# A change to a kernel

A Trainium2 kernel in raw Bass for eight cores. Each change is traced through the code before it is run; then its result is given, and at the end why.

## The inputs

From the reference program:

~~~python
kernel_name = 'mk_sandwich_d1_jaxref_1024_27425e'
def setup_inputs(seed: int = 0):
    np.random.seed(seed)
    _w = jnp.asarray
    def _L0_attn_setup():
        import jax, jax.numpy as jnp
        import numpy as np
        NUM_HEADS = 16
        WINDOW = 256
        def _sliding_window_attn(x, wq, wk, wv, wo):
            B, S, D = x.shape
            H, W = (NUM_HEADS, WINDOW)
            Dh = D // H
            nb = S // W
            def proj(w):
                y = (x @ w.T).reshape(B, nb, W, H, Dh)
                return y.transpose(0, 3, 1, 2, 4)
            q = proj(wq)
            k = proj(wk)
            v = proj(wv)
            zpad = jnp.zeros((B, H, 1, W, Dh), dtype=x.dtype)
            kpad = jnp.concatenate([zpad, k], axis=2)
            vpad = jnp.concatenate([zpad, v], axis=2)
            k2 = jnp.concatenate([kpad[:, :, :-1], kpad[:, :, 1:]], axis=3)
            v2 = jnp.concatenate([vpad[:, :, :-1], vpad[:, :, 1:]], axis=3)
            scores = jnp.einsum('bhjqd,bhjkd->bhjqk', q, k2) / jnp.sqrt(jnp.asarray(Dh, dtype=x.dtype))
            qi = jnp.arange(W)[:, None]
            ki = jnp.arange(2 * W)[None, :]
            band = (ki >= qi + 1) & (ki <= qi + W)
            kpos_ok = (jnp.arange(nb)[:, None, None] - 1) * W + ki[None] >= 0
            mask = band[None] & kpos_ok
            neg = jnp.finfo(scores.dtype).min
            scores = jnp.where(mask[None, None], scores, neg)
            attn = jax.nn.softmax(scores, axis=-1)
            out = jnp.einsum('bhjqk,bhjkd->bhjqd', attn, v2)
            out = out.transpose(0, 2, 3, 1, 4).reshape(B, S, D)
            return out @ wo.T
        key = jax.random.key(seed)
        k1, k2, k3, k4, k5 = jax.random.split(key, 5)
        B, S, D = (2, 4096, 1024)
        scale = 0.02
        return {'x': jax.random.normal(k1, (B, S, D), dtype=jnp.float32), 'wq': jax.random.normal(k2, (D, D), dtype=jnp.float32) * scale, 'wk': jax.random.normal(k3, (D, D), dtype=jnp.float32) * scale, 'wv': jax.random.normal(k4, (D, D), dtype=jnp.float32) * scale, 'wo': jax.random.normal(k5, (D, D), dtype=jnp.float32) * scale}
    _L0_attn_in = _L0_attn_setup()
    def _L0_ffn_setup():
        import jax, jax.numpy as jnp
        import numpy as np
        INPUT_SIZE = 1024
        OUTPUT_SIZE = 1024
        key = jax.random.key(seed)
        kx, kt, kp, ktn, kpn = jax.random.split(key, 5)
        x = jax.random.normal(kx, (8, 2048, INPUT_SIZE), dtype=jnp.float32)
        theta = jax.random.normal(kt, (INPUT_SIZE, OUTPUT_SIZE), dtype=jnp.float32) * 0.02
        phi = jax.random.normal(kp, (INPUT_SIZE, OUTPUT_SIZE), dtype=jnp.float32) * 0.02
        theta_noise = jax.random.normal(ktn, (INPUT_SIZE, OUTPUT_SIZE), dtype=jnp.float32) * 0.01
        phi_noise = jax.random.normal(kpn, (INPUT_SIZE, OUTPUT_SIZE), dtype=jnp.float32) * 0.01
        return {'x': x, 'theta': theta, 'phi': phi, 'theta_noise': theta_noise, 'phi_noise': phi_noise}
    _L0_ffn_in = _L0_ffn_setup()
    _d = {
        "L0_attn_x": _L0_attn_in["x"],
        "L0_attn_wq": _L0_attn_in["wq"],
        "L0_attn_wk": _L0_attn_in["wk"],
        "L0_attn_wv": _L0_attn_in["wv"],
        "L0_attn_wo": _L0_attn_in["wo"],
        "L0_ffn_theta": _L0_ffn_in["theta"],
        "L0_ffn_phi": _L0_ffn_in["phi"],
        "L0_ffn_theta_noise": _L0_ffn_in["theta_noise"],
        "L0_ffn_phi_noise": _L0_ffn_in["phi_noise"],
    }
    _x0 = _d["L0_attn_x"]
    _d["L0_attn_x"] = jax.random.normal(jax.random.fold_in(jax.random.key(seed), 1), (16, 2048, 1024), dtype=_x0.dtype)
    del _x0
    return _d
~~~

## The kernel

This version passes the check below. Parts that the changes do not touch are left out, as marked.

~~~python
import contextlib
import numpy as np
import concourse.bass as bass
import concourse.mybir as mybir
from concourse.bass_utils import run_bass_kernel_spmd
F32 = mybir.dt.float32
BF16 = mybir.dt.bfloat16
AF = mybir.ActivationFunctionType
ALU = mybir.AluOpType
AX = mybir.AxisListType
D = 1024
DH = 64
W = 256
KC = 8
HP = 8
NBLK = 8
SEQS = 2
NB = SEQS * NBLK
# ... lines 19 to 22 left out
LN_X, LN_O, LN_M = 24, 64, (104, 144)
K_, Q_, V_, O_ = range(4)
T1, T3, T2, T4 = range(4)
class Signal:
# ... lines 27 to 29 left out
    def tick(self, *key):
        self.value += 1
        self.counts[self.name, key] = self.value
        return self.sem, 1
    def land(self, *key):
        self.value += 16
        self.counts[self.name, key] = self.value
        return self.sem, 16
    def at(self, *key):
        return self, self.counts.get((self.name, key), 1) if self.draft else self.counts[self.name, key]
# ... lines 40 to 44 left out
    def wait_ge(self, *events):
        for signal, value in events:
            if value > self.past.get(signal.name, 0):
                self.past[signal.name] = value
                self.e.wait_ge(signal.sem, value)
def tiles(g, qs):
    return range(2 - qs, 3) if g % NBLK == 0 else range(3)
def work_order():
    out = []
    turn = {"d": 0, "s": 0, "banks": DB, "staged": True}
    later = []
# ... lines 56 to 60 left out
    def emit(stage, *a):
        if stage == "kq":
            g, m, which, half = a
            if half == 0:
                held["kq"] = dense_bank()
            out.append((stage, *a, held["kq"]))
        elif stage == "v":
            if a[2] == 0:
                held["v"] = (dense_bank(), dense_bank())
            out.append((stage, *a, held["v"]))
        elif stage == "o":
            g, tt, nh, third = a
            if third == 0:
# ... lines 74 to 80 stand in the diff
                held["f"] = dense_bank()
            out.append((stage, *a, held["f"]))
            if third == 2 and r == 1:
                root(b, tt, nh, nh == 1)
        elif stage == "scores":
            banks = [SB[(turn["s"] + e2) % 4] for e2 in range(2)]
            turn["s"] += 2
            out.append((stage, *a, banks))
        elif stage in ("p1", "p2", "p7"):
            out.append((stage, *a, dense_bank()))
            if stage == "p2" and a[1] == 1:
                root(a[0], 0, 0, False)
        else:
            out.append((stage, *a))
            if stage == "p5" and a[1] == 1:
                root(a[0], 1, 1, False)
            elif stage == "p4" and a[1] == 1:
                root(a[0], 1, 0, True)
            elif stage == "p3" and a[1] == 1:
                root(a[0], 0, 1, True)
# ... lines 101 to 111 left out
        for _ in range(min(n, len(steps))):
# ... lines 113 to 186 left out
    for g in range(NB):
        last = g == NB - 1
        for s in range(HP):
# ... lines 190 to 208 left out
            def nxt(stage, *a):
                if s < 7:
                    emit(stage, g, s + 1, *a)
                elif not last:
                    emit(stage, g + 1, 0, *a)
            def go(n):
                if later:
                    part(later.pop(0))
                run(dense, n)
            per = {4: [1, 1, 1, 1, 0], 5: [1, 1, 1, 1, 1], 6: [1, 1, 1, 1, 2],
                   7: [1, 2, 1, 1, 2]}.get(len(dense), [2, 2, 2, 2, 2])
            if len(dense) == 4 and s in (2, 3, 4, 5, 6):
                per = [1, 1, 1, 0, 1]
            nxt("scores", 0)
            go(per[0])
            nxt("scores", 1)
# ... lines 225 to 242 stand in the diff
                chunks = range((g - 1) * 16 // (NB - 2), min(g * 16 // (NB - 2), 16))
                for i in chunks:
                    later += trig_chunk(i)
                done = 5 if len(chunks) < 2 else 6
            if s == done:
                drain(later)
                emit("r_load", g)
            if s == (2 if last else done):
                later += x_norm(g + 2)
            if s == 7 and g == NB - 2:
# ... lines 253 to 255 left out
            if s == 6 and last:
                drain(later)
# ... lines 258 to 266 left out
    rows = rows_parts(2)
# ... lines 268 to 285 left out
    for b in range(2, NB):
        emit("res_load", b)
        rows = rows_parts(b + 1) if b + 1 < NB else []
# ... lines 289 to 294 left out
    drain(later)
    return out
def build(counts, draft):
    T = NB * W
    nc = bass.Bass("TRN2", target_bir_lowering=False, dynamic_dma_scratch_size=1024)
    x_d = nc.dram_tensor("x", [T, D], F32, kind="ExternalInput").ap()
    y_d = nc.dram_tensor("y", [T, D], F32, kind="ExternalOutput").ap()
    w_d = [nc.dram_tensor(n, [D, D], F32, kind="ExternalInput").ap() for n in ["wkT", "wqT", "wvT", "woT"]]
    tr_d = [[nc.dram_tensor(n, [D, D], F32, kind="ExternalInput").ap() for n in p]
# ... lines 304 to 307 left out
    x2_d = nc.dram_tensor("x2", [T, D], F32).ap()
    trig_d = nc.dram_tensor("trig", [2, 2, 128, KC * D], BF16).ap()
    sums_d = nc.dram_tensor("sums", [2, 2, 128, 8192], BF16).ap()
    with contextlib.ExitStack() as ctx:
        E = ctx.enter_context
        wreg = [E(nc.sbuf_tensor(f"wreg{i}", [128, 16384], BF16)) for i in range(4)]
        x_sb = E(nc.sbuf_tensor("x_sb", [128, 2048], F32))
        xth = E(nc.sbuf_tensor("xth", [128, 2048], BF16))
        xtl = E(nc.sbuf_tensor("xtl", [128, 2048], BF16))
# ... lines 317 to 327 stand in the diff
        cst = E(nc.sbuf_tensor("cst_s", [128, 8], F32))
        stats = E(nc.sbuf_tensor("stats", [128, 180], F32))
        bank = [E(nc.psum_tensor(f"pb{i}", [128, 512], F32)) for i in range(8)]
        def signal(name):
            return Signal(E(nc.semaphore(name)), name, counts, draft)
# ... lines 333 to 335 left out
        d_x, d_xt, d_trig, d_res, d_p = (signals(n, 2) for n in ["d_x", "d_xt", "d_trig", "d_res", "d_p"])
        d_y, d_sums = signals("d_y", 2), signals("d_sums", 2)
        d_wa, d_wb, d_turn = signals("d_wa", 6), signals("d_wb", 4), signals("d_turn", 4)
        pe_xt, pe_kq, pe_v, pe_o, pe_score, pe_av, pe_f, pe_prod = (
            signal(n) for n in ["pe_xt", "pe_kq", "pe_v", "pe_o", "pe_score", "pe_av", "pe_f", "pe_prod"])
        ve_own, ve_var, ve_xn, ve_xlo, ve_xtl, ve_wlo, ve_v, ve_top, ve_rec, ve_plo, ve_kq = (
            signal(n) for n in ["ve_own", "ve_var", "ve_xn", "ve_xlo", "ve_xtl", "ve_wlo", "ve_v", "ve_top", "ve_rec",
                                "ve_plo", "ve_kq"])
        ve_aolo, ve_on, ve_tsum, ve_quart, ve_tlo, ve_msum, ve_mn, ve_y, ve_sum, ve_low, ve_tot = (
            signal(n) for n in ["ve_aolo", "ve_on", "ve_tsum", "ve_quart", "ve_tlo", "ve_msum", "ve_mn", "ve_y",
                                "ve_sum", "ve_low", "ve_tot"])
        ac_xhi, ac_xth, ac_whi, ac_kq, ac_v, ac_exp, ac_mask, ac_aohi, ac_o, ac_sin, ac_thi, ac_sq, ac_root, ac_high, ac_keep = (
            signal(n) for n in ["ac_xhi", "ac_xth", "ac_whi", "ac_kq", "ac_v", "ac_exp", "ac_mask", "ac_aohi", "ac_o", "ac_sin",
                                "ac_thi", "ac_sq", "ac_root", "ac_high", "ac_keep"])
        po_rstd, po_prob, po_res, po_y, po_mn = (
            signal(n) for n in ["po_rstd", "po_prob", "po_res", "po_y", "po_mn"])
        order = work_order()
        def wh(r, kc, c0, n):
            return wreg[r][:, kc * 1024 + c0:kc * 1024 + c0 + n]
        def wl(r, kc, c0, n):
            return wreg[r][:, 8192 + kc * 1024 + c0:8192 + kc * 1024 + c0 + n]
# ... lines 357 to 371 stand in the diff
            return (kbf[:, h * 4096 + m * 512 + c0:h * 4096 + m * 512 + c0 + n] for h in range(2))
        def v_cols(g, tt, c0, n):
            return (vbf[:, (g % 2) * 4096 + h * 2048 + tt * 1024 + c0:
                        (g % 2) * 4096 + h * 2048 + tt * 1024 + c0 + n] for h in range(2))
        xts = [(xth[:], xtl[:]), (qbf[:, 0:2048], qbf[:, 2048:4096])]
# ... lines 377 to 379 left out
        def staged(which, c):
            if which == O_:
                return (r_sb[:], v_sb[:, 2048:4096])[c % 2], d_wa[4 + c % 2]
            st, ds = (f32w, d_wb) if which == Q_ else (f32o, d_wa)
            return st[:, c * 2048:(c + 1) * 2048], ds[c]
        def wo_stage(kc):
            h = kc % 2
            return staged(O_, kc // 2)[0][:, h * 1024:(h + 1) * 1024]
        res = [f32w[:, 0:2048], f32w[:, 2048:4096]]
        sq, mg = f32w[:, 4096:6144], f32w[:, 6144:8192]
# ... lines 390 to 396 stand in the diff
        ta, tb = r_sb[:, 0:1024], r_sb[:, 1024:2048]
        quarter = [x_sb[:, i * 512:(i + 1) * 512] for i in range(4)]
        srow = [r_sb[:, i * 512:(i + 1) * 512] for i in range(4)]
        slo = r_sb[:].bitcast(BF16)
        def tail(b):
            return b == NB - 1
# ... lines 403 to 406 left out
        def ao_bank(s):
            return bank[AB][:] if s == 1 else bank[AB][:, (s % 2) * 256:(s % 2) * 256 + 256]
        def sync_program(e):
            sp = Issuer(e)
            def x_load(n):
                if n == 1:
                    sp.wait_ge(pe_xt.at(0))
                elif 1 < n < NB + 2:
                    sp.wait_ge(d_xt[0].now())
                elif n == NB + 2:
                    sp.wait_ge(d_xt[1].now())
                if n >= NB:
                    sp.wait_ge(d_x2.now())
                src, blk = (x_d, n) if n < NB else (x2_d, n - NB)
                for tt in range(2):
                    r0 = blk * W + tt * 128
                    e.dma_start(out=halves[tt], in_=src[r0:r0 + 128, :]).then_inc(*d_x[tt].land(n))
            def consts():
                e.dma_start(out=cst[:], in_=cst_d).then_inc(*d_const.land("cst"))
                e.dma_start(out=eye, in_=eye_d).then_inc(*d_const.land("eye"))
                e.dma_start(out=mask32, in_=mask_d).then_inc(*d_const.land("all"))
# ... lines 428 to 430 left out
            def w_load(which, c):
                stage, d_w = staged(which, c)
                if which == V_:
                    if c == 0:
                        sp.wait_ge(ac_whi.at(K_, "tile", 1), ve_wlo.at(K_, "tile", 1))
                    else:
                        sp.wait_ge(ac_whi.at(K_, c), ve_wlo.at(K_, c))
                if which == O_ and c >= 2:
                    k = 2 * (c - 2) + 1
                    sp.wait_ge(ac_whi.at(O_, "tile", k), ve_wlo.at(O_, "tile", k))
                src = w_d[which][c * 256:(c + 1) * 256, :].rearrange("(a p) d -> p a d", p=128)
                e.dma_start(out=stage.rearrange("p (a d) -> p a d", d=D), in_=src).then_inc(*d_w.land(which, c))
            def xt_rows(n):
                par = 1 if n == NB + 1 else 0
                if par:
                    sp.wait_ge(pe_score.at(NB - 1, 7, 1))
                else:
                    sp.wait_ge(ve_v.at(n - 1, 1, 1))
                sp.wait_ge(*(ac_xhi.at(n, i) for i in range(2)), *(ve_xlo.at(n, i) for i in range(2)))
                for tt in range(2):
                    for dst, src in zip(xts[par], (xnh[:, tt * 1024:(tt + 1) * 1024],
# ... lines 452 to 480 stand in the diff
                    *d_x2.land(g, tt))
            def r_free():
                sp.wait_ge(d_x2.now(), ve_wlo.at(O_, "tile", 7))
            chunk = {"last": None}
            def t_load(i):
                which, kc, c0 = i // 8, i % 8 // 2, i % 2 * 256
                r_free()
                if i > 0:
                    sp.wait_ge(ve_tlo.at(i - 1, 1))
                for n, dst in enumerate((ta, tb)):
                    for j in range(2):
                        r0 = (kc + 4 * j) * 128
                        src = tr_d[which][n][r0:r0 + 128, :].rearrange("p (j c) -> p j c", j=2)[:, :, c0:c0 + 256]
                        e.dma_start(out=dst[:, j * 512:(j + 1) * 512].rearrange("p (j c) -> p j c", j=2),
                                    in_=src).then_inc(*d_tin.land(i))
                chunk["last"] = i
            def t_store(i):
                which, kc, c0 = i // 8, i % 8 // 2, i % 2 * 256
                sp.wait_ge(ac_thi.at(i, 0), ve_tlo.at(i, 0))
                for n in range(2):
                    for j in range(2):
                        o = (kc + 4 * j) * D
                        dst = trig_d[which, n, :, o:o + D].rearrange("p (j c) -> p j c", j=2)[:, :, c0:c0 + 256]
                        src = obf[:, n * 1024 + j * 512:n * 1024 + (j + 1) * 512].rearrange("p (j c) -> p j c", j=2)
                        e.dma_start(out=dst, in_=src).then_inc(*d_tout.land(i, 0))
            def s_store(i):
                which, kc, c0 = i // 8, i % 8 // 2, i % 2 * 256
                sp.wait_ge(ac_thi.at(i, 1), ve_tlo.at(i, 1))
                for n in range(2):
                    dst = sums_d[which, n].rearrange("p (q k) -> p q k", q=4)[
                        :, :, kc * 512 + c0:kc * 512 + c0 + 256]
                    src = obf[:, n * 1024:(n + 1) * 1024].rearrange("p (q c) -> p q c", q=4)
                    e.dma_start(out=dst, in_=src).then_inc(*d_tout.land(i, 1))
            def r_load(g):
# ... lines 515 to 526 left out
            def sums_load(r):
                if r == 1:
                    sp.wait_ge(pe_av.at(NB - 1, 7))
                else:
                    sp.wait_ge(pe_o.at(NB - 1, 1, 1))
                for n in range(2):
                    e.dma_start(out=sums[r][n], in_=sums_d[r, n]).then_inc(*d_sums[r].land())
            def res_load(b):
                if b == 0:
                    sp.wait_ge(ve_v.at(NB - 1, 1, 1))
                if b > 1:
                    sp.wait_ge(d_y[b % 2].now())
# ... lines 539 to 542 left out
            def m_app(b, tt):
                r0 = b * W + tt * 128
                for h, done in ((0, ve_y), (1, po_y)):
                    sp.wait_ge(done.at(b, tt))
# ... lines 547 to 549 left out
            def r_turn_a(b):
                dah, dal = qrt[b % 2][0]
                if b < 4:
                    sp.wait_ge(pe_o.at(NB - 1, 1, 1))
                else:
                    sp.wait_ge(pe_prod.at(b - 2, "p3", 0), pe_prod.at(b - 2, "p3", 1))
                sp.wait_ge(ac_high.at(b, "a"), ve_low.at(b, "a"), ac_high.at(b, "a2"), ve_low.at(b, "a2"))
                for n, (c, w) in enumerate(((0, 1024), (1024, 512))):
                    for dst, src in ((dah, xnh), (dal, xlo)):
                        e.dma_start_transpose(out=dst[:, c:c + w].rearrange("p (k t) -> p k t", t=128),
                                              in_=src[:, c:c + w]).then_inc(*d_turn[n].land(b))
            def r_turn_s(b, q):
# ... lines 562 to 568 stand in the diff
                if b + 1 < NB:
                    sp.wait_ge(d_turn[0].now(), d_turn[1].now())
                    for tt in range(2):
                        r0 = (b + 1) * W + tt * 128
                        e.dma_start(out=halves[tt], in_=x2_d[r0:r0 + 128, :]).then_inc(*d_x[tt].land(NB + b + 1))
            def last_row(b):
                r0 = b * W
                for h in (1, 0):
                    sp.wait_ge(ve_y.at(b, "last", h))
# ... lines 578 to 585 stand in the diff
                if stage in stages:
                    stages[stage](*a)
            sp.wait_ge(d_y[0].now(), d_y[1].now())
        def tensor_program(e):
            pe = Issuer(e)
# ... lines 591 to 598 left out
            def wait_xt(n, f):
                if n < 1:
                    pe.wait_ge(ac_xth.at(n, f), ve_xtl.at(n, f))
                else:
                    pe.wait_ge(d_xt[1 if n == NB + 1 else 0].at(n))
# ... lines 604 to 681 left out
            def scores(g, hp, qs, banks):
                j0 = g % NBLK == 0
                c0 = tiles(g, qs)[0] * 128
# ... lines 685 to 694 left out
                for a, z, buf, tk in pieces:
                    terms = three(*q_cols(hp, qs * 128, 128), *k_cols(hp, buf * 256 + tk, z - a))
                    for n, (q, k) in enumerate(terms):
                        for e2 in range(2):
                            rows = slice(64 * e2, 64 * e2 + 64)
# ... lines 700 to 703 left out
            def attend(g, hp):
                b, h0 = AB, (hp % 2) * 256
                pe.wait_ge(d_p[0].at(g, hp), d_p[1].at(g, hp))
                pe.wait_ge(ve_v.at(g, hp // 4, 1))
                take(b)
                plan = [(g, 0, (0, 2), (1, 1)), (g, 1, (1, 2))]
                if g % NBLK > 0:
                    plan = [(g - 1, 1, (0, 1), (1, 0)), plan[0], (g - 1, 0, (0, 0)), plan[1]]
                for n, (gv, tt, *places) in enumerate(plan):
                    for i in range(3):
                        for e2 in range(2):
                            vh, vl = v_cols(gv, tt, (2 * hp + e2) * DH, DH)
                            lv, low = ((vh, 0), (vh, 1), (vl, 0))[i]
                            (qs, p) = places[0]
                            t0 = pt_tile(low, e2, qs, p)
                            if len(places) == 2:
                                rp = pt[:, t0:t0 + 12:11, :]
                                out = bank[b][64 * e2:64 * e2 + 64, h0:h0 + 256].rearrange("p (a b) -> p a b", b=128)
                            else:
                                rp = pt[:, t0, :]
                                out = bank[b][64 * e2:64 * e2 + 64, h0 + qs * 128:h0 + qs * 128 + 128]
                            t = e.matmul(out, lv, rp, start=(n == 0 and i == 0), stop=(n == len(plan) - 1 and i == 2))
                t.then_inc(*pe_av.tick(g, hp))
                if hp > 0:
                    read_out[b] = ve_aolo.at(g, hp)
# ... lines 729 to 800 left out
        def vector_program(e):
            ve = Issuer(e)
            def own(t, *more):
                t.then_inc(*ve_own.tick())
                ve.wait_ge(ve_own.now())
            def bn(src, base, i):
                for h in range(2):
                    o = base + i * 12 + h * 6
                    t = e.bn_stats(stats[:, o:o + 6], src[:, h * 512:(h + 1) * 512])
                return t
# ... lines 811 to 818 left out
            def normed(dst, src, base, i):
                return e.tensor_scalar(dst, src, stats[:, base + 24 + 2 * i:base + 25 + 2 * i],
                                       stats[:, base + 30 + i:base + 31 + i], op0=ALU.subtract, op1=ALU.mult)
            def low(dst, src, hi):
                return e.scalar_tensor_tensor(dst, src, 1.0, hi, op0=ALU.mult, op1=ALU.subtract)
# ... lines 824 to 870 left out
            def x_stat(n, i):
                ve.wait_ge(d_x[i].at(n))
                bn(halves[i], LN_X, i).then_inc(*ve_own.tick())
# ... lines 874 to 876 left out
            def x_app(n, i):
                ve.wait_ge(po_rstd.at("x", n))
                normed(halves[i], halves[i], LN_X, i).then_inc(*ve_xn.tick(n, i))
            def x_low(n, i):
                ve.wait_ge(ac_xhi.at(n, i))
                low(xlo[:, i * 2048:i * 2048 + 1024], halves[i], xnh[:, i * 1024:(i + 1) * 1024]).then_inc(
                    *ve_xlo.tick(n, i))
            def v(g, nh, k2, banks):
                if k2 < 3:
                    return
                for tt in range(2):
                    hi, lo = v_cols(g, tt, nh * 512, 512)
                    ve.wait_ge(ac_v.at(g, nh, tt))
                    low(lo, bank[banks[tt]][:], hi).then_inc(*ve_v.tick(g, nh, tt))
            def scores(g, hp, qs, banks):
                c0 = tiles(g, qs)[0] * 128
                col = (hp % 2) * 12 + qs * 6
                ve.wait_ge(pe_score.at(g, hp, qs))
                ve.wait_ge(ac_mask.at())
                for e2 in range(2):
                    sc = bank[banks[e2]][:, c0:384]
                    if c0 == 0:
                        edge = bank[banks[e2]][:, 0:512].rearrange("p (a b) -> p a b", b=256)[:, :, 0:128]
                        medge = mask[:].rearrange("p (a b) -> p a b", b=128)
                    else:
                        edge, medge = bank[banks[e2]][:, 256:384], mask[:, 128:256]
                    own(e.tensor_tensor(edge, edge, medge, ALU.add))
                    e.tensor_reduce(stats[:, col + e2:col + e2 + 1], sc, axis=AX.X, op=ALU.max,
                                    negate=True).then_inc(*ve_top.tick(g, hp, qs, e2))
            def recip(g, hp, qs):
                col = (hp % 2) * 12 + qs * 6
                ve.wait_ge(ac_exp.at(g, hp, qs, 1))
# ... lines 909 to 919 stand in the diff
                ve.wait_ge(ac_aohi.at(g, s))
                if g > 0:
                    ve.wait_ge(pe_o.at(g - 1, 1, 1))
# ... lines 923 to 933 stand in the diff
                    t = e.scalar_tensor_tensor(ta, ta, HALF_PI_REST, tb, op0=ALU.add, op1=ALU.add)
                else:
                    t = e.tensor_add(ta, ta, tb)
                t.then_inc(*ve_tsum.tick(i))
            def t_quart(i, n):
# ... lines 939 to 952 left out
            def t_low(i, n):
                ve.wait_ge(ac_thi.at(i, n))
                low(obf[:, 1024:2048], (tb, ta)[n], obf[:, 0:1024]).then_inc(*ve_tlo.tick(i, n))
# ... lines 956 to 968 left out
            def m_app(b, tt):
                ve.wait_ge(po_rstd.at("m", b, tt))
                row = tt * 1024
                for h in (1, 0):
# ... lines 973 to 976 left out
                    else:
# ... lines 978 to 980 left out
                        e.tensor_tensor(rh, rh, mh, ALU.add).then_inc(*ve_y.tick(b, tt))
# ... lines 982 to 987 left out
            def s_free(b):
                if b == 2:
                    ve.wait_ge(d_x2.at(NB - 1, 1))
                else:
                    ve.wait_ge(d_turn[2].at(b - 1), d_turn[3].at(b - 1))
            def r_sums(b, q):
                a11, a12, a21, a22 = quarter
                if q == 0:
                    ve.wait_ge(ve_xn.at(NB + b, 1))
# ... lines 997 to 1003 left out
            def r_low_a(b):
                ve.wait_ge(ac_high.at(b, "a"), ve_sum.at(b, 1))
                low(xlo[:, 0:1024], halves[0], xnh[:, 0:1024]).then_inc(*ve_low.tick(b, "a"))
            def r_low_a2(b):
                ve.wait_ge(ac_high.at(b, "a2"), ve_low.at(b, "a"))
                low(xlo[:, 1024:1536], quarter[3], xnh[:, 1024:1536]).then_inc(*ve_low.tick(b, "a2"))
            def r_low_s(b, q):
                c = slice(q * 1024, (q + 1) * 1024)
# ... lines 1012 to 1018 stand in the diff
                    ve.wait_ge(ve_msum.at(b - 1, tt, nh))
                elif nh == 0:
                    ve.wait_ge(ve_y.at(b - 1, tt))
                else:
                    ve.wait_ge(po_y.at(b - 1, tt))
            def total(b, r, name, held, tt, nh, prod):
# ... lines 1025 to 1027 left out
                e.tensor_tensor(part_of(r, tt, nh), bank[in_bank[r, name]][:], hold[n], ALU.add).then_inc(
# ... lines 1029 to 1050 left out
            def last_row(b):
                o = LN_M[0]
                own(e.bn_aggr(stats[:, o + 24:o + 26], stats[:, o:o + 18]))
                e.tensor_scalar_add(stats[:, o + 28:o + 29], stats[:, o + 25:o + 26], EPS).then_inc(
# ... lines 1055 to 1075 left out
        def scalar_program(e):
            ac = Issuer(e)
            def copy(dst, src, **k):
                return e.activation(dst, src, AF.Copy, **k)
# ... lines 1080 to 1082 left out
            def x_high_t(n, f, b):
                ac.wait_ge(pe_xt.at(0) if (n, f) == (0, 3) else pe_xt.at(n, f))
                copy(xth[:, f * 512:(f + 1) * 512], bank[b][:]).then_inc(*ac_xth.tick(n, f))
# ... lines 1086 to 1088 left out
            def wk_split(kc):
                ac.wait_ge(d_wa[(0, 5)[kc]].at("tile", kc))
                copy(wreg[K_][:, kc * 1024:(kc + 1) * 1024], f32o[:, kc * 1024:(kc + 1) * 1024]).then_inc(
                    *ac_whi.tick(K_, "tile", kc))
            def w_split(which, c):
                stage, d_w = staged(which, c)
                ac.wait_ge(d_w.at(which, c))
                if which == V_:
                    ac.wait_ge(ve_wlo.at(Q_, 3))
                copy(wreg[which][:, c * 2048:(c + 1) * 2048], stage).then_inc(*ac_whi.tick(which, c))
            def wo_hi(kc):
                ac.wait_ge(staged(O_, kc // 2)[1].at(O_, kc // 2), ve_wlo.at(V_, 3))
                copy(wreg[O_][:, kc * 1024:(kc + 1) * 1024], wo_stage(kc)).then_inc(*ac_whi.tick(O_, "tile", kc))
            def kq_out(which, g, m, b):
                ac.wait_ge(pe_kq.at(which, g, m))
                if g > 0:
                    ac.wait_ge(pe_score.at(g - 1, m, 1))
                hi, _ = k_cols(m, (g % 2) * 256, 256) if which == K_ else q_cols(m, 0, 256)
                copy(hi, bank[b][:, 0:256], scale=(1.0, 0.125)[which]).then_inc(*ac_kq.tick(which, g, m))
# ... lines 1108 to 1113 left out
            def v(g, nh, k2, banks):
                if k2 < 3:
                    return
                for tt in range(2):
                    hi, _ = v_cols(g, tt, nh * 512, 512)
                    ac.wait_ge(pe_v.at(g, nh, 3, tt))
# ... lines 1120 to 1158 stand in the diff
                ac.wait_ge(ve_tsum.at(i))
                if i < 8:
                    t = e.activation(tb, ta, AF.Sin, bias=cst[:, 0:1], scale=1.0)
                else:
                    t = e.activation(tb, ta, AF.Sin)
                t.then_inc(*ac_sin.tick(i))
            def t_high(i, n):
                if n == 0:
                    ac.wait_ge(ac_sin.at(i))
# ... lines 1168 to 1173 stand in the diff
            def s_store(i):
                o_user["at"] = d_tout.at(i, 1)
            def part_free(b, r, tt, nh):
                if b > 0:
                    ac.wait_ge((ve_y, po_y)[nh].at(b - 1, tt) if r else ve_msum.at(b - 1, tt, nh))
            def f(b, tt, nh, r, third, k):
                if third == 2:
                    ac.wait_ge(pe_f.at(b, tt, nh, r))
                    part_free(b, r, tt, nh)
                    e.activation(part_of(r, tt, nh), bank[k][:], AF.Square).then_inc(*ac_sq.tick(b, r, tt, nh))
            def m_root(b, tt, nh):
                m = part_of(1, tt, nh)
                ac.wait_ge(ve_msum.at(b, tt, nh))
                e.activation(m, m, AF.Sqrt).then_inc(*ac_root.tick(b, tt, nh))
            def high(dst, src, b, *key):
                copy(dst, src).then_inc(*ac_high.tick(b, *key))
            def r_high_a(b):
                ac.wait_ge(ve_xn.at(NB + b, 0))
                if b == 2:
                    ac.wait_ge(d_xt[1].at(NB + 1))
                else:
                    ac.wait_ge(d_turn[1].at(b - 1))
                    ac.wait_ge(d_turn[0].at(b - 1))
                high(xnh[:, 0:1024], halves[0], b, "a")
            def r_high_a2(b):
                ac.wait_ge(ve_xn.at(NB + b, 1))
                high(xnh[:, 1024:1536], quarter[3], b, "a2")
            def r_high_s(b, q):
                c = slice(q * 1024, (q + 1) * 1024)
                ac.wait_ge(ve_sum.at(b, q))
                if b == 2:
# ... lines 1205 to 1211 stand in the diff
                ac.wait_ge(pe_prod.at(b, prod, r))
                if n in hold_user:
                    ac.wait_ge(hold_user[n])
                copy(hold[n], bank[in_bank[r, bank_name]][:]).then_inc(*ac_keep.tick(b, name, r))
            def square(b, r, tt, nh):
                part = part_of(r, tt, nh)
                ac.wait_ge(ve_tot.at(b, r, tt, nh))
# ... lines 1219 to 1224 left out
            def p7(b, r, k):
                in_bank[r, "b"] = k
                if tail(b):
                    ac.wait_ge(d_turn[0].at(b), d_turn[1].at(b))
# ... lines 1229 to 1238 left out
            def p3(b, r):
                ac.wait_ge(pe_prod.at(b, "p3", r))
                part_free(b, r, 0, 1)
                e.activation(part_of(r, 0, 1), bank[in_bank[r, "a"]][:], AF.Square).then_inc(*ac_sq.tick(b, r, 0, 1))
            def p3_part(b, q):
                c = slice(q * 256, (q + 1) * 256)
                ac.wait_ge(pe_prod.at(b, "p3_part", q))
                part_free(b, 1, 0, 1)
                e.activation(part_of(1, 0, 1)[:, c], bank[in_bank[1, "a"]][:, c], AF.Square).then_inc(
                    *ac_sq.tick(b, "part", q))
            def p3_norm(b, q):
                m = part_of(1, 0, 1)[:, q * 256:(q + 1) * 256]
                ac.wait_ge(ve_msum.at(b, "part", q))
# ... lines 1252 to 1258 stand in the diff
                      "p3_norm": p3_norm}
            for stage, *a in order:
                if stage in stages:
                    stages[stage](*a)
        def gpsimd_program(e):
            po = Issuer(e)
            def rstd(base, n, *key):
                po.wait_ge(ve_var.at(*key), d_const.at("all"))
                e.tensor_tensor(stats[:, base + 30:base + 30 + n], stats[:, base + 28:base + 28 + n],
                                cst[:, 2:2 + n], ALU.pow).then_inc(*po_rstd.tick(*key))
            def norm_first():
                rstd(LN_X, 1, "x", 0, 0)
                rstd(LN_O, 1, "x", 0, 1)
            def x_rstd(n):
                rstd(LN_X, 2, "x", n)
            def r_rstd(b):
                rstd(LN_X, 2, "x", NB + b)
            def o_stat(g, tt):
                rstd(LN_O, 1, "o", g, tt)
            def m_stat(b, tt, nh, fin):
                if fin:
                    rstd(LN_M[tt], 1, "m", b, tt)
# ... lines 1281 to 1296 stand in the diff
                e.tensor_tensor(res[b % 2][:, c], res[b % 2][:, c], mg[:, c], ALU.add).then_inc(*po_y.tick(b, tt))
            def last_row(b):
                o = LN_M[0]
                rstd(o, 1, "last", b)
                mh = mg[:, 0:512]
                po.wait_ge(po_rstd.at("last", b))
                e.tensor_scalar(mh, mh, stats[:, o + 24:o + 25], stats[:, o + 30:o + 31], op0=ALU.subtract,
                                op1=ALU.mult).then_inc(*po_mn.tick(b))
            stages = {"norm_first": norm_first, "x_rstd": x_rstd, "r_rstd": r_rstd, "o_stat": o_stat,
                      "m_stat": m_stat, "soft": soft, "o_app": o_app, "m_app": m_app, "last_row": last_row}
# ... lines 1307 to 1309 left out
        block = E(nc.Block())
        @block.sync
        def _(e):
            sync_program(e)
        @block.tensor
        def _(e):
            tensor_program(e)
        @block.vector
        def _(e):
            vector_program(e)
        @block.scalar
        def _(e):
            scalar_program(e)
        @block.gpsimd
        def _(e):
# ... lines 1325 to 1375 left out
~~~

## The check

Each version is built for the chip and then run in the instruction-level simulator with its race detector on. The run must end, and the outputs must be finite and agree with the reference within bounds. A version can fail by a data race, a semaphore race, a deadlock, NaN or inf, wrong values, a read of memory that it has not written, or a refusal by the build. The simulator fills memory that was never written with NaN and refuses most reads of bytes that still belong to an earlier tile. The race detector takes semaphore waits and drains, with what follows from them, as order. Queue order serves between TensorE's matmuls and transposes, except in the row-tile case below; on another engine it does not order a compute instruction's write after an earlier compute instruction's read, whatever the distance. It also counts as data races, when nothing orders them, two engines on one PSUM bank and 32-partition quadrant, reads included; two matmuls from different row tiles of one tiling mode into one bank and quadrant; and two Pool instructions in which different Q7 cores both read or both write the same 16 partitions, the cores being counted from each operand's start partition. A wait on an engine's compute instruction covers its earlier compute instructions. Most reads of SBUF or PSUM bytes last written under another tensor's name are refused, padding included.

## Change 1, to the kernel above

~~~diff
--- before.py
+++ after.py
@@ -74,7 +74,7 @@
                 held["o"] = dense_bank()
             out.append((stage, *a, held["o"]))
             if third == 2 and nh == 1:
-                later.extend([("o_stat", g, tt), ("o_app", g, tt)])
+                later.extend([("o_stat", g, tt), ("o_app", g, tt), ("o_store", g, tt)])
         elif stage == "f":
             b, tt, nh, r, third = a
             if third == 0:
@@ -225,18 +225,20 @@
             nxt("recip", 0)
             go(per[1])
             nxt("soft", 0, 0)
+            nxt("recip", 1)
+            nxt("soft", 0, 1)
+            go(per[2])
             emit("attend", g, s)
-            nxt("recip", 1)
-            go(per[2])
-            nxt("soft", 0, 1)
             nxt("soft", 1, 0)
+            nxt("soft", 1, 1)
             if s == 0:
                 emit("xt_rows", g + 1)
-            if s > 0:
+            go(per[3])
+            if s > 1:
                 emit("attend_out", g, s)
-            go(per[3])
-            nxt("soft", 1, 1)
             go(per[4])
+            if s == 1:
+                emit("attend_out", g, s)
             if s == 0:
                 emit("x_load", g + 2)
             if s == 2 and g > 0:
@@ -317,11 +319,11 @@
         q_sb = E(nc.sbuf_tensor("q_sb", [128, 2048], F32))
         k_sb = E(nc.sbuf_tensor("k_sb", [128, 4096], F32))
         v_sb = E(nc.sbuf_tensor("v_sb", [128, 4096], F32))
-        p_sb = E(nc.sbuf_tensor("p_sb", [128, 1920], F32))
+        p_sb = E(nc.sbuf_tensor("p_sb", [128, 1152], F32))
+        phl = E(nc.sbuf_tensor("phl", [128, 3072], BF16))
         pt_sb = E(nc.sbuf_tensor("pt_sb", [128, 1536], F32))
         aoh = E(nc.sbuf_tensor("aoh", [128, 2048], BF16))
         aol = E(nc.sbuf_tensor("aol", [128, 2048], BF16))
-        o_sb = E(nc.sbuf_tensor("o_sb", [128, 1024], F32))
         r_sb = E(nc.sbuf_tensor("r_sb", [128, 2048], F32))
         xnh = E(nc.sbuf_tensor("xnh", [128, 2048], BF16))
         mask = E(nc.sbuf_tensor("mask_s", [128, 256], BF16))
@@ -357,15 +359,27 @@
         def three(hi_a, lo_a, hi_b, lo_b):
             return [(hi_a, hi_b), (hi_a, lo_b), (lo_a, hi_b)]
         eye, mask32 = pt_sb[:, 0:128], pt_sb[:, 128:384]
-        qbf, obf, kbf, vbf = (t[:].bitcast(BF16) for t in (q_sb, o_sb, k_sb, v_sb))
+        qbf, kbf, vbf = (t[:].bitcast(BF16) for t in (q_sb, k_sb, v_sb))
         pbf, ptbf, wbf = p_sb[:].bitcast(BF16), pt_sb[:].bitcast(BF16), wreg[3][:]
+        obf, xn32 = xnh[:], xnh[:].bitcast(F32)
+        shf = pbf[:, 0:2048]
         pt = ptbf.rearrange("p (t c) -> p t c", c=128)
-        def unit(e2, qs):
-            return qs * 960 + e2 * 576
+        def serial(g, hp, qs, e2):
+            return (g * HP + hp) * 4 + qs * 2 + e2
+        def unit(g, hp, qs, e2):
+            return serial(g, hp, qs, e2) % 3 * 384
+        def unit_before(g, hp, qs, e2):
+            n = serial(g, hp, qs, e2) - 3
+            return n // 32, n // 4 % 8, n // 2 % 2, n % 2
         def split(e2, qs):
-            return qs * 1920 + (768, 384)[e2], qs * 1920 + (0, 1152)[e2]
+            return qs * 1536 + e2 * 384, qs * 1536 + 768 + e2 * 384
         def pt_tile(low, e2, qs, p):
-            return qs * 12 + (6 if low == e2 else 0) + e2 * 3 + p
+            return qs * 12 + low * 6 + e2 * 3 + p
+        def before(g, hp):
+            n = g * HP + hp - 1
+            return n // HP, n % HP
+        def o_buf(g):
+            return xn32 if g < NB - 1 else p_sb[:, 0:1024]
         def q_cols(m, c0, n):
             return (qbf[:, h * 2048 + m * 256 + c0:h * 2048 + m * 256 + c0 + n] for h in range(2))
         def k_cols(m, c0, n):
@@ -390,7 +404,7 @@
         def part_of(r, tt, nh):
             o = tt * 1024 + nh * 512
             return (sq, mg)[r][:, o:o + 512]
-        qrt = [((pbf[:, 0:1536], pbf[:, 1536:3072]), (aoh[:], aol[:])),
+        qrt = [((phl[:, 0:1536], phl[:, 1536:3072]), (aoh[:], aol[:])),
                ((ptbf[:, 0:1536], ptbf[:, 1536:3072]), (xth[:], xtl[:]))]
         sums = [(wbf[:, 0:8192], wbf[:, 8192:16384]), (kbf, vbf)]
         hold = [v[:, i * 512:(i + 1) * 512] for v, n in ((q_sb, 4), (x_sb, 2)) for i in range(n)]
@@ -452,29 +466,26 @@
                                                    xlo[:, tt * 2048:tt * 2048 + 1024])):
                         dst = dst.rearrange("p (k t) -> p k t", t=256)[:, :, tt * 128:(tt + 1) * 128]
                         e.dma_start_transpose(out=dst, in_=src).then_inc(*d_xt[par].land(n))
-            read_pt = {"by": None}
             def soft(g, hp, qs, e2):
                 if e2 == 0:
                     return
                 c0 = tiles(g, qs)[0] * 128
                 sp.wait_ge(po_prob.at(g, hp, qs, 1))
-                if read_pt["by"]:
-                    sp.wait_ge(pe_av.at(*read_pt["by"]))
+                if g + hp > 0:
+                    sp.wait_ge(pe_av.at(*before(g, hp)))
                 for block in range(2):
                     if block:
                         sp.wait_ge(ve_plo.at(g, hp, qs, 1))
-                    src, t0 = qs * 1920 + block * 768, qs * 12 + block * 6
+                    src, t0 = qs * 1536 + block * 768, qs * 12 + block * 6
                     if c0 == 0:
-                        e.dma_start_transpose(out=pt[:, t0:t0 + 6, :], in_=pbf[:, src:src + 768]).then_inc(
+                        e.dma_start_transpose(out=pt[:, t0:t0 + 6, :], in_=phl[:, src:src + 768]).then_inc(
                             *d_p[qs].land(g, hp))
                     else:
                         for j in range(2):
                             e.dma_start_transpose(
                                 out=pt[:, t0 + 3 * j + c0 // 128:t0 + 3 * j + 3, :],
-                                in_=pbf[:, src + j * 384 + c0:src + (j + 1) * 384]).then_inc(*d_p[qs].land(g, hp))
-            def attend(g, hp):
-                read_pt["by"] = (g, hp)
-            def o_app(g, tt):
+                                in_=phl[:, src + j * 384 + c0:src + (j + 1) * 384]).then_inc(*d_p[qs].land(g, hp))
+            def o_store(g, tt):
                 r0 = g * W + tt * 128
                 sp.wait_ge(po_res.at(g, tt))
                 e.dma_start(out=x2_d[r0:r0 + 128, :], in_=r_sb[:, tt * 1024:(tt + 1) * 1024]).then_inc(
@@ -562,7 +573,7 @@
                 dsh, dsl = qrt[b % 2][1]
                 c = slice(q * 1024, (q + 1) * 1024)
                 sp.wait_ge(ac_high.at(b, "s", q), ve_low.at(b, "s", q))
-                for dst, src in ((dsh, obf), (dsl, slo)):
+                for dst, src in ((dsh, shf), (dsl, slo)):
                     e.dma_start_transpose(out=dst[:, c].rearrange("p (k t) -> p k t", t=128),
                                           in_=src[:, c]).then_inc(*d_turn[2 + q].land(b))
             def r_next(b):
@@ -578,8 +589,8 @@
                     e.dma_start(out=y_d[r0:r0 + 128, h * 512:(h + 1) * 512],
                                 in_=res[b % 2][:, h * 512:(h + 1) * 512]).then_inc(*d_y[b % 2].land(b, 0, h))
             stages = {"x_load": x_load, "consts": consts, "wk_tile": wk_tile, "w_load": w_load, "xt_rows": xt_rows,
-                      "soft": soft, "attend": attend,
-                      "o_app": o_app, "t_load": t_load, "t_store": t_store, "s_store": s_store, "r_load": r_load,
+                      "soft": soft,
+                      "o_store": o_store, "t_load": t_load, "t_store": t_store, "s_store": s_store, "r_load": r_load,
                       "trig_load": trig_load, "sums_load": sums_load, "res_load": res_load, "m_app": m_app,
                       "r_turn_a": r_turn_a, "r_turn_s": r_turn_s, "r_next": r_next, "last_row": last_row}
             for stage, *a in order:
@@ -909,11 +920,13 @@
                 e.reciprocal(stats[:, col + 4:col + 6], stats[:, col + 2:col + 4]).then_inc(*ve_rec.tick(g, hp, qs))
             def soft(g, hp, qs, e2):
                 c0 = tiles(g, qs)[0] * 128
-                u, (h, l) = unit(e2, qs), split(e2, qs)
+                u, (h, l) = unit(g, hp, qs, e2), split(e2, qs)
                 col = (hp % 2) * 12 + qs * 6
                 ve.wait_ge(po_prob.at(g, hp, qs, e2))
-                e.scalar_tensor_tensor(pbf[:, l + c0:l + 384], p_sb[:, u + c0:u + 384],
-                                       stats[:, col + 4 + e2:col + 5 + e2], pbf[:, h + c0:h + 384], op0=ALU.mult,
+                if g + hp > 0:
+                    ve.wait_ge(d_p[qs].at(*before(g, hp)))
+                e.scalar_tensor_tensor(phl[:, l + c0:l + 384], p_sb[:, u + c0:u + 384],
+                                       stats[:, col + 4 + e2:col + 5 + e2], phl[:, h + c0:h + 384], op0=ALU.mult,
                                        op1=ALU.subtract).then_inc(*ve_plo.tick(g, hp, qs, e2))
             def attend_out(g, s):
                 c = ao_cols(s)
@@ -923,11 +936,11 @@
                 low(aol[:, c], ao_bank(s), aoh[:, c]).then_inc(*ve_aolo.tick(g, s))
             def o_stat(g, tt):
                 ve.wait_ge(ac_o.at(g, tt, 1))
-                own(bn(o_sb[:], LN_O, 0))
+                own(bn(o_buf(g), LN_O, 0))
                 variance(LN_O, 1, "o", g, tt)
             def o_app(g, tt):
                 ve.wait_ge(po_rstd.at("o", g, tt))
-                normed(o_sb[:], o_sb[:], LN_O, 0).then_inc(*ve_on.tick(g, tt))
+                normed(o_buf(g), o_buf(g), LN_O, 0).then_inc(*ve_on.tick(g, tt))
             def t_sum(i):
                 ve.wait_ge(d_tin.at(i))
                 if i < 8:
@@ -1012,7 +1025,7 @@
                 ve.wait_ge(ac_high.at(b, "s", q), ve_sum.at(b, 1))
                 if q == 1:
                     ve.wait_ge(ve_low.at(b, "s", 0))
-                low(slo[:, c], r_sb[:, c], obf[:, c]).then_inc(*ve_low.tick(b, "s", q))
+                low(slo[:, c], r_sb[:, c], shf[:, c]).then_inc(*ve_low.tick(b, "s", q))
             in_bank = {}
             def part_free(b, r, tt, nh):
                 if r == 0:
@@ -1120,39 +1133,41 @@
                     if g > 0:
                         ac.wait_ge(pe_av.at(g - 1, 4 * nh + 3), ve_wlo.at(O_, "tile", 7))
                     copy(hi, bank[banks[tt]][:]).then_inc(*ac_v.tick(g, nh, tt))
+            o_user = {"at": None, "rows": None}
+            def o_free():
+                if o_user["at"]:
+                    ac.wait_ge(o_user["at"])
+            def xt_rows(n):
+                o_user["rows"] = d_xt[0 if n <= NB else 1].at(n)
             def x_high(n, i):
                 ac.wait_ge(ve_xn.at(n, i))
                 if n > 1:
                     ac.wait_ge(d_xt[0].at(n - 1))
+                o_free()
                 copy(xnh[:, i * 1024:(i + 1) * 1024], halves[i]).then_inc(*ac_xhi.tick(n, i))
-            moved = {}
             def scores(g, hp, qs, banks):
                 c0 = tiles(g, qs)[0] * 128
                 col = (hp % 2) * 12 + qs * 6
                 for e2 in range(2):
-                    u = unit(e2, qs)
+                    u = unit(g, hp, qs, e2)
                     ac.wait_ge(ve_top.at(g, hp, qs, e2))
-                    if qs in moved:
-                        ac.wait_ge(moved[qs])
+                    if serial(g, hp, qs, e2) > 2:
+                        ac.wait_ge(ve_plo.at(*unit_before(g, hp, qs, e2)))
                     e.activation(p_sb[:, u + c0:u + 384], bank[banks[e2]][:, c0:384], AF.Exp,
                                  bias=stats[:, col + e2:col + e2 + 1], scale=1.0,
                                  accum_out=stats[:, col + 2 + e2:col + 3 + e2]).then_inc(*ac_exp.tick(g, hp, qs, e2))
-            def soft(g, hp, qs, e2):
-                moved[qs] = d_p[qs].at(g, hp)
             def attend_out(g, s):
                 ac.wait_ge(pe_av.at(g, s))
                 if g > 0:
                     ac.wait_ge(pe_o.at(g - 1, 1, 1))
                 copy(aoh[:, ao_cols(s)], ao_bank(s)).then_inc(*ac_aohi.tick(g, s))
-            o_user = {"at": None}
-            def o_free():
-                if o_user["at"]:
-                    ac.wait_ge(o_user["at"])
             def o(g, tt, nh, third, b):
                 if third == 2:
                     ac.wait_ge(pe_o.at(g, tt, nh))
                     o_free()
-                    copy(o_sb[:, nh * 512:(nh + 1) * 512], bank[b][:]).then_inc(*ac_o.tick(g, tt, nh))
+                    if g < NB - 1:
+                        ac.wait_ge(o_user["rows"])
+                    copy(o_buf(g)[:, nh * 512:(nh + 1) * 512], bank[b][:]).then_inc(*ac_o.tick(g, tt, nh))
             def o_app(g, tt):
                 o_user["at"] = po_res.at(g, tt)
             def t_sin(i):
@@ -1168,6 +1183,7 @@
                 else:
                     ac.wait_ge(ve_quart.at(i, 2))
                 o_free()
+                ac.wait_ge(o_user["rows"])
                 copy(obf[:, 0:1024], (tb, ta)[n]).then_inc(*ac_thi.tick(i, n))
             def t_store(i):
                 o_user["at"] = d_tout.at(i, 0)
@@ -1205,7 +1221,7 @@
                     ac.wait_ge(d_x2.at(NB - 1, 1))
                 else:
                     ac.wait_ge(d_turn[2].at(b - 1), d_turn[3].at(b - 1))
-                high(obf[:, c], r_sb[:, c], b, "s", q)
+                high(shf[:, c], r_sb[:, c], b, "s", q)
             in_bank, hold_user = {}, {}
             def keep(b, r, bank_name, name, prod):
                 n = hold_of(b, name, r)
@@ -1252,7 +1268,7 @@
                 e.activation(m, m, AF.Sqrt).then_inc(*ac_root.tick(b, "part", q))
             stages = {"consts": consts, "xt_first": xt_first, "wk_split": wk_split,
                       "w_split": w_split, "wo_hi": wo_hi, "first_kq": first_kq, "kq": kq, "v": v, "x_high": x_high,
-                      "scores": scores, "soft": soft, "attend_out": attend_out, "o": o,
+                      "scores": scores, "xt_rows": xt_rows, "attend_out": attend_out, "o": o,
                       "o_app": o_app, "t_sin": t_sin, "t_high": t_high, "t_store": t_store, "s_store": s_store,
                       "f": f, "m_root": m_root, "r_high_a": r_high_a, "r_high_a2": r_high_a2, "r_high_s": r_high_s,
                       "p1": p1, "p2": p2, "p3": p3, "p4": p4, "p5": p5, "p6": p6, "p7": p7, "p3_part": p3_part,
@@ -1281,16 +1297,16 @@
             def soft(g, hp, qs, e2):
                 c0 = tiles(g, qs)[0] * 128
                 col = (hp % 2) * 12 + qs * 6
-                u, (h, _) = unit(e2, qs), split(e2, qs)
+                u, (h, _) = unit(g, hp, qs, e2), split(e2, qs)
                 po.wait_ge(ve_rec.at(g, hp, qs))
-                if e2 == 1:
-                    po.wait_ge(ve_plo.at(g, hp, qs, 0))
-                e.tensor_scalar(pbf[:, h + c0:h + 384], p_sb[:, u + c0:u + 384], stats[:, col + 4 + e2:col + 5 + e2],
+                if g + hp > 0:
+                    po.wait_ge(d_p[qs].at(*before(g, hp)))
+                e.tensor_scalar(phl[:, h + c0:h + 384], p_sb[:, u + c0:u + 384], stats[:, col + 4 + e2:col + 5 + e2],
                                 1.0, op0=ALU.mult, op1=ALU.mult).then_inc(*po_prob.tick(g, hp, qs, e2))
             def o_app(g, tt):
                 r = r_sb[:, tt * 1024:(tt + 1) * 1024]
                 po.wait_ge(ve_on.at(g, tt), d_r.at(g))
-                e.tensor_tensor(r, r, o_sb[:], ALU.add).then_inc(*po_res.tick(g, tt))
+                e.tensor_tensor(r, r, o_buf(g), ALU.add).then_inc(*po_res.tick(g, tt))
             def m_app(b, tt):
                 c = slice(tt * 1024 + 512, tt * 1024 + 1024)
                 po.wait_ge(ve_mn.at(b, tt), d_res[b % 2].at(b))
~~~

### Trace

1. The diff, hunk by hunk.
- `work_order`: `o_store` joins `later`. `recip 1` and `soft 0 1` move ahead of `attend`. `attend_out` moves behind `go(per[3])`, or behind `go(per[4])` at s = 1.
- SBUF: `p_sb` shrinks from 1920 to 1152 floats, `phl` (3072 bf16) is new, `o_sb` goes.
- Views: `obf` and `xn32` are now `xnh`; `shf` is `pbf[:, 0:2048]`; `unit` becomes a ring of three 384-float slots; `split` and `pt_tile` are renumbered; `o_buf` is new.
- `qrt[0][0]` moves to `phl`.
- SP: `soft` waits `pe_av.at(*before(g, hp))`; `o_app` becomes `o_store`; `r_turn_s` reads `shf`.
- DVE: `soft`, `o_stat`, `o_app` and `r_low_s` use the new buffers, with a `d_p` wait.
- ACT: `xt_rows` records `o_user["rows"]`; `x_high`, `o` and `t_high` gain waits; exp waits `ve_plo` of `unit_before`; `moved` goes; `r_high_s` writes `shf`.
- Pool: `soft` writes `phl` behind `d_p`; `o_app` reads `o_buf(g)`.

2. Space and operands. Per partition, `p_sb` loses 3072 bytes, `phl` adds 6144 and `o_sb` gives back 4096, a net saving of 1024 bytes. `shf` ends at bf16 element 2048 of 2304, and `o_buf(15)` at float 1024 of 1152. All are SBUF operands that ACT, DVE, Pool and DMA may touch. The views are bitcasts of one tensor, so no name is crossed.

3. Tile numbering. `split` puts hi at `qs*1536 + e2*384` and lo 768 later. SP block 0 sends the first 768 columns to tiles `qs*12 + 0..5`, block 1 to `qs*12 + 6..11`. `pt_tile` gives `qs*12 + low*6 + e2*3 + p`, which agrees. The paired read `t0:t0 + 12:11` goes from (qs 0, p) to (qs 1, p-1), a distance of 12 - 1 = 11. This closes.

4. `phl` reuse. Can Pool overwrite hi while SP still transposes the head before? `po.wait_ge(d_p[qs].at(*before(g, hp)))` waits for the landing. DVE has the same wait for lo. That landing also follows `ve_plo(..., 1)`, so DVE's reads of old hi are covered. `pt` is guarded by `pe_av.at(*before(g, hp))`. Closed.

5. `xnh` reuse. The o copy waits `o_user["rows"]`, and `xt_rows` on SP had waited `ac_xhi` and `ve_xlo`. `x_high` waits `o_free()`, meaning `po_res` or the last `d_tout`. This needs the o copies of block g-1 to be emitted after `xt_rows(g+1)` at s = 0. The dense lists that decide it are left out, so that place stays undecided. In block 15 the output goes to `p_sb`. Its copy waits `pe_o(15, ...)`, behind `attend(15, 7)` and hence behind `d_p`, `po_prob` and `ve_plo`; the old readers are finished.

6. `shf` at b = 2. `r_high_s` waits `d_x2.at(NB - 1, 1)`, which follows `po_res(15, 1)`, the last read of `o_buf(15)`. Later b wait `d_turn[2]` and `d_turn[3]`. `phl` as `qrt[0][0]` is first written behind `pe_o.at(NB - 1, 1, 1)`. Closed.

7. The ring of three. For head hp, call the base serial B; it is a multiple of 4.
- (qs 0, e2 0) = B waits on B-3, the preceding head's (0, 1).
- (0, 1) = B+1 waits on B-2, the preceding head's (1, 0).
- (1, 0) = B+2 waits on B-1, the preceding head's (1, 1).
- (1, 1) = B+3 waits on B, that is (0, 0) of the same head.

With g = 1, hp = 3, B = 44: serial 47 waits `ve_plo.at(1, 3, 0, 0)`. So the second exp inside ACT's `scores(g, hp, 1)` needs DVE's `soft(g, hp, 0, 0)`.

8. Is that soft reachable while ACT stands there? The emission order is `scores 0`, `go(per[0])`, `scores 1`, `recip 0`, `go(per[1])`, `soft 0 0`.
- ACT's queue: exp (1,0), exp (1,1) waiting `ve_plo(0,0)`, then whatever `go(per[1])` gives ACT.
- DVE's queue: `scores 1`, `recip 0`, whatever `go(per[1])` gives DVE, then `soft 0 0`.

The Trainium skill's PSUM page states that the ScalarE and VectorE queues are strict FIFO. Neither can step around its stalled head.

`recip 0` needs only `ac_exp(0, 1)`, already issued. Pool's prob needs `ve_rec` and the previous `d_p`; these arrive. What matters is a DVE stage in `go(per[1])` that waits for an ACT stage of the same `go`.

9. Does `go(per[1])` contain such a pair? Every printed `per` list has `per[1]` equal to 1 or 2, so it advances dense work in each head with work left. `v` at `k2 == 3` is such a pair: ACT does `copy(hi, ...).then_inc(*ac_v.tick(g, nh, tt))`, DVE does `ve.wait_ge(ac_v.at(g, nh, tt))`. With a list of the default [2, 2, 2, 2, 2] that opens with four v steps, k2 = 2 and 3 fall exactly in `go(per[1])`.

`kq` is the more frequent case. `held["kq"]` is one bank, so the halves of an item run together. With one step per `go` and an item starting the list, half 1 is the second step. ACT's `kq_out` then ticks `ac_kq`, and a DVE low part (`ve_kq` exists) would wait for it. The DVE body and the dense lists are left out, so the exact head is not provable. A `later` item can also pair `x_high` with `x_low`, or `t_high` with `t_low`, if one part holds both.

10. The cycle for such a head: ACT exp (1,1) waits `ve_plo(g, hp, 0, 0)`; DVE holds it behind a low part waiting `ac_v` or `ac_kq`; that tick stands behind exp (1,1) on ACT. No other engine can supply either. The removed wait, `moved[qs]` on `d_p` of the previous head, did not reach forward in the list like this.

11. The moved attends. SP's `soft(g, s+1, 0, 1)` waits `pe_av(g, s)`, emitted just afterwards on PE. PE needs `d_p(g, s)` from the previous trip, with no need of SP's new item. That closes, apart from the cycle of step 10, which would stop it too.

12. Weighing. Buffers, layout and rows close, save for the unseen place of the o copies. The forward wait of the fourth exp on its own head's first soft, with dense work emitted between them, is the strongest fault. It is independent of timing once a low part falls in `go(per[1])`, and over 16 blocks of eight heads that is likely. The forecast is a deadlock.

Verdict before the run: it deadlocks (chance of passing: 36 in 100).

### Result

The version deadlocked.

~~~text
DeadlockException: Deadlock detected!
simulate(): machine quiescent with 5 timeline(s) still parked — deadlock:
  Core 0: ACT waits for DVE, DVE waits for ACT.
  Core 0: ACT is stuck at I-27594 (EventSemaphore, just before kernel.py:1156): ve_plo (Sem150) is 8 and must be >= 9. DVE I-21016 (TensorScalarPtr, kernel.py:928) would add 1, but comes 4 instructions after I-21012, where DVE is stuck; 503 more instructions would add to it.
  Core 0: DVE is stuck at I-21012 (EventSemaphore, just before kernel.py:857): ac_kq (Sem166) is 16 and must be >= 17. ACT I-27599 (Activation, kernel.py:1092) would add 1, but comes 5 instructions after I-27594, where ACT is stuck; 239 more instructions would add to it.
  Core 0: PL is stuck at I-31187 (EventSemaphore, just before kernel.py:1304): ve_rec (Sem149) is 5 and must be >= 6. DVE I-21018 (Reciprocal, kernel.py:920) would add 1, but comes 6 instructions after I-21012, where DVE is stuck; 250 more instructions would add to it.
  Core 0: PE is stuck at I-3030 (EventSemaphore, just before kernel.py:711): ac_exp (Sem168) is 11 and must be >= 12. ACT I-27595 (Activation, kernel.py:1156) would add 1, but comes 1 instruction after I-27594, where ACT is stuck; 500 more instructions would add to it.
  Core 0: SP is stuck at I-118 (EventSemaphore, just before kernel.py:485): ve_plo (Sem150) is 8 and must be >= 10. DVE I-21016 (TensorScalarPtr, kernel.py:928) would add 1, but comes 4 instructions after I-21012, where DVE is stuck; 503 more instructions would add to it.
~~~

## Trying a fix

Step 10's cycle, with the kq pair from step 9: g = 0, hp = 2, B = 8. Serial 11's exp waits `ve_plo` 9; DVE stands at `ac_kq` 17, five instructions behind that exp. `soft 0 0` must precede `scores 1`; four slots would need 1536 more bytes.

~~~diff
--- before.py
+++ after.py
@@ -222,8 +222,8 @@
             nxt("scores", 0)
             go(per[0])
+            nxt("recip", 0)
+            nxt("soft", 0, 0)
             nxt("scores", 1)
-            nxt("recip", 0)
             go(per[1])
-            nxt("soft", 0, 0)
             nxt("recip", 1)
             nxt("soft", 0, 1)
~~~

The fourth exp now waits for a soft emitted before its own stage, with no dense work between, so this ring wait looks backward. Pool and DVE reach `soft 0 0` needing only `scores 0` and the previous head's transposes. No space or slot changes. SP's wait for the attend emitted after `soft 0 1`, and the unseen place of the o copies in `xnh`, remain risks, but likely hold. Chance of passing: 75 in 100.

The patched version passed the check.

The pass confirms that the cycle is gone and no second deadlock lay behind it; no chip ran it. The patch cures the fault but orders more than needed. "must precede `scores 1`" is too strong: preceding `go(per[1])` suffices by the printed waits. DVE's maxima of `scores 1` now wait behind Pool's first prob, an overlap given up. "five instructions behind that exp" is also false: five behind the wait, four behind the exp. "needing only `scores 0` and the previous head's transposes" holds for the printed waits of recip and soft, but DVE's queue also passes the dense work of `go(per[0])` first; ACT's share of that work stands ahead of the fourth exp, and its bodies are partly left out.

## Why change 1 failed

The rule: an exp may wait for a soft of its own head only if DVE reaches and runs that soft without waiting, directly or through another engine, for ACT's later work. The ring of three brought this wait in. Before the change, `unit(e2, qs)` gave every (qs, e2) its own slot, whose exp waited, besides its own `ve_top`, only for the previous head's `d_p`. A chip would hang too: the waits are in the program and both queues are strict FIFO.

The trace in hindsight. Steps 7 to 10 hold and decided it: the wait of serial B+3 on B, the dense work before `soft 0 0`, and the two in-order queues. The `kq` case of step 9 is the one that ran; the `v` case was not run to a result. That DVE waits on `ac_kq` in that place was a guess from left-out lines, confirmed by the message, though the message does not show that the waiting stage is a low part. The head, which the trace could not fix, follows from the message's counts. The doubt of step 5, o copies against `xt_rows`, stands alike in the patched version; its pass shows no fault there in the simulator only.

To carry over. When a per-head buffer becomes a ring shorter than the head's uses, work out which serial each refill waits for. For each such use, and above all for one in the same head, check in emission order that neither it nor any work before it on the releasing engine waits, directly or through a third engine, for the refilling engine's later work.
